# Second-sweep causal masking moved from TensorE to GpSimd, with a four-slot probability ring and paired PV groups

A Trainium2 kernel in raw Bass, reviewed for correctness before it was run.

## The reference

~~~python
import numpy as np
import jax
import jax.numpy as jnp
def _softmax(x, axis=-1):
    return jax.nn.softmax(x, axis=axis)
def _gelu(x):
    return jax.nn.gelu(x, approximate=True)
def _silu(x):
    return jax.nn.silu(x)
def _sigmoid(x):
    return jax.nn.sigmoid(x)
def _layernorm(x, axis=-1, eps=1e-05):
    m = jnp.mean(x, axis=axis, keepdims=True)
    v = jnp.var(x, axis=axis, keepdims=True)
    return (x - m) / jnp.sqrt(v + eps)
def _scatter_add(tgt, idx, src, axis=0):
    return tgt.at[idx].add(src)
def _segment_sum(src, seg, n):
    return jax.ops.segment_sum(src, seg, n)
kernel_name = 'mk_macaron_d1_jaxref_r8_602ba0'
def setup_inputs(seed: int=0):
    np.random.seed(seed)
    _w = jnp.asarray
    def _L0_attn_setup():
        import jax, jax.numpy as jnp
        import numpy as np
        N_EMBD = 128
        N_HEAD = 16
        HEAD_DIM = N_EMBD // N_HEAD
        LATENT_DIM = N_EMBD // 2
        B, T = (4, 256)
        key = jax.random.key(seed)
        ks = jax.random.split(key, 5)
        def init(k, fan_in, fan_out):
            bound = 1.0 / np.sqrt(fan_in)
            return jax.random.uniform(k, (fan_in, fan_out), jnp.float32, -bound, bound)
        return {'x': jax.random.normal(ks[0], (B, T, N_EMBD), jnp.float32), 'Wc_down': init(ks[1], N_EMBD, LATENT_DIM), 'Wq_up': init(ks[2], LATENT_DIM, N_EMBD), 'Wkv_up': init(ks[3], LATENT_DIM, 2 * HEAD_DIM), 'Wc_proj': init(ks[4], N_EMBD, N_EMBD)}
    _L0_attn_in = _L0_attn_setup()
    def _L0_ffn_setup():
        import jax, jax.numpy as jnp
        import numpy as np
        B, N, D = (4, 256, 128)
        SPARSITY = 0.01
        key = jax.random.key(seed)
        k1, k2, k3 = jax.random.split(key, 3)
        x = jax.random.normal(k1, (B, N, D), dtype=jnp.float32)
        spatial = jax.random.normal(k2, (D, D), dtype=jnp.float32) * 0.02
        freq = jnp.fft.fft(spatial, axis=-1)
        k = int(D * SPARSITY)
        mag = jnp.abs(freq)
        kth = jax.lax.top_k(mag, k)[0][:, -1:]
        w_sparse = jnp.where(mag >= kth, freq, 0.0 + 0j)
        bias = jax.random.normal(k3, (D,), dtype=jnp.float32) * 0.01
        return {'x': x, 'w_freq_real': jnp.real(w_sparse).astype(jnp.float32), 'w_freq_imag': jnp.imag(w_sparse).astype(jnp.float32), 'bias': bias}
    _L0_ffn_in = _L0_ffn_setup()
    _d = {'L0_attn_x': _L0_attn_in['x'], 'L0_attn_Wc_down': _L0_attn_in['Wc_down'], 'L0_attn_Wq_up': _L0_attn_in['Wq_up'], 'L0_attn_Wkv_up': _L0_attn_in['Wkv_up'], 'L0_attn_Wc_proj': _L0_attn_in['Wc_proj'], 'L0_ffn_w_freq_real': _L0_ffn_in['w_freq_real'], 'L0_ffn_w_freq_imag': _L0_ffn_in['w_freq_imag'], 'L0_ffn_bias': _L0_ffn_in['bias']}
    _x0 = _d['L0_attn_x']
    _d['L0_attn_x'] = jax.random.normal(jax.random.fold_in(jax.random.key(seed), 1), (4, 1024, 128), dtype=_x0.dtype)
    del _x0
    return _d
def reference(L0_attn_x, L0_attn_Wc_down, L0_attn_Wq_up, L0_attn_Wkv_up, L0_attn_Wc_proj, L0_ffn_w_freq_real, L0_ffn_w_freq_imag, L0_ffn_bias):
    def _L0_attn_ref(x, Wc_down, Wq_up, Wkv_up, Wc_proj):
        import jax, jax.numpy as jnp
        import numpy as np
        N_EMBD = 128
        N_HEAD = 16
        HEAD_DIM = N_EMBD // N_HEAD
        LATENT_DIM = N_EMBD // 2
        B, T = (4, 256)
        Bsz, Tlen, C = x.shape
        latent = x @ Wc_down
        q = (latent @ Wq_up).reshape(Bsz, Tlen, N_HEAD, HEAD_DIM)
        kv = latent @ Wkv_up
        k, v = (kv[..., :HEAD_DIM], kv[..., HEAD_DIM:])
        scale = 1.0 / np.sqrt(HEAD_DIM)
        att = jnp.einsum('bthd,bsd->bhts', q, k) * scale
        causal = jnp.tril(jnp.ones((Tlen, Tlen), dtype=bool))
        att = jnp.where(causal[None, None], att, -jnp.inf)
        att = jax.nn.softmax(att, axis=-1)
        y = jnp.einsum('bhts,bsd->bthd', att, v).reshape(Bsz, Tlen, C)
        return y @ Wc_proj
    def _L0_ffn_ref(x, w_freq_real, w_freq_imag, bias):
        import jax, jax.numpy as jnp
        import numpy as np
        B, N, D = (4, 256, 128)
        SPARSITY = 0.01
        w = jax.lax.complex(w_freq_real, w_freq_imag)
        x_freq = jnp.fft.fft(x, axis=-1)
        y_freq = jnp.einsum('bnd,do->bno', x_freq, w)
        y = jnp.real(jnp.fft.ifft(y_freq, axis=-1))
        return y + bias
    x = L0_attn_x
    x = x + 0.5 * _L0_ffn_ref(_layernorm(x, axis=-1), L0_ffn_w_freq_real, L0_ffn_w_freq_imag, L0_ffn_bias)
    x = x + _L0_attn_ref(_layernorm(x, axis=-1), L0_attn_Wc_down, L0_attn_Wq_up, L0_attn_Wkv_up, L0_attn_Wc_proj)
    x = x + 0.5 * _L0_ffn_ref(_layernorm(x, axis=-1), L0_ffn_w_freq_real, L0_ffn_w_freq_imag, L0_ffn_bias)
    return x
_drawn_inputs = setup_inputs
def setup_inputs(seed=0):
    import zlib
    import numpy as np
    out = dict(_drawn_inputs(seed))
    spreads = {}
    factors = {'L0_attn_Wc_down': 4.031,
     'L0_attn_Wq_up': 8.0,
     'L0_attn_Wkv_up': 3.8,
     'L0_attn_Wc_proj': 3.942,
     'L0_ffn_bias': 6.128}
    for name, (base, spread) in spreads.items():
        noise = np.random.default_rng([zlib.crc32(name.encode()), seed]).standard_normal(out[name].shape)
        drawn = base * np.exp(spread * noise) if base else spread * noise
        out[name] = jnp.asarray(drawn.astype(out[name].dtype))
    for name, factor in factors.items():
        out[name] = (out[name] * factor).astype(out[name].dtype)
    return out
~~~

## The kernel before

This version passed the check below.

Parts that the change does not touch are left out, as marked.

~~~python
from contextlib import ExitStack
import numpy as np
import concourse.bass as bass
from concourse import mybir
B, T, D = 4, 1024, 128
HEADS, HD, LATENT = 16, 8, 64
P = 128
BLK = 512
BLOCKS = B * T // BLK
TILES = BLK // P
GH = 4
GROUPS = HEADS // GH
UNITS = B * GROUPS
BODIES = UNITS // 2
PARTS = 3
ROWS = PARTS * PARTS * HD
ROWS_ALL = 96
NT = T // P
TAIL_S1 = 5
LEAD = 15
PRO_AHEAD, EPI_BEHIND = 3, 2
PAUSES = {"proj": 2, "ffn": 2, "q": 2, "kv": 1}
POST_TICKS, JOB_TICKS = 1, 2
EPS = 1e-5
RSQRT_BITS = float(0x5F3759DF)
SCALE = 1.0 / float(np.sqrt(HD))
HIDE = -1e38
C_ID, C_COS, C_SIN, C_NSIN, C_CAUSAL, C_ALL = 0, 128, 256, 384, 512, 640
def constants():
    c = np.zeros((P, C_ALL), np.float64)
    j = np.arange(P)
    turn = 2 * np.pi * (np.outer(j, j) % P) / P
    c[:, C_ID:C_ID + P] = np.eye(P)
    c[:, C_COS:C_COS + P] = np.cos(turn)
    c[:, C_SIN:C_SIN + P] = np.sin(turn)
    c[:, C_NSIN:C_NSIN + P] = -np.sin(turn)
    c[:, C_CAUSAL:C_CAUSAL + P] = np.where(j[:, None] > j[None, :], HIDE, 0.0)
    return c.astype(np.float32)
def sweep1_tiles():
    out = []
    for tb in range(NT):
        keys = P * (tb + 1)
        for lo in range(0, keys, 512):
            width = min(512, keys - lo)
            heads = min(512 // width, GH // 2 if tb == 0 else GH)
            out += [(tb, lo, width, h, heads, lo + width == keys) for h in range(0, GH, heads)]
    return out
S1 = sweep1_tiles()
N1 = len(S1)
S1_BANKS = 3
assert N1 % S1_BANKS == 0 and LEAD % S1_BANKS == 0
def s1_cost(tile):
    return 67 + tile[2] * tile[4] / 0.96
def groups_of(k):
    out = []
    for c in range(2):
        for i in range(4 * c + 4):
            first = max(0, P * i - 512 * c)
            out.append((k, c, i, 512 - first, first))
    return out
DVE_COST = {"ln1a": 2000, "ln1b": 600, "ln2b": 600, "ln3b": 600, "ffn": 3200, "proj": 3200, "ffn3": 600,
            "q": 1400, "kv": 1000, "sel": 600, "mT": 250, "max": 800}
def body_schedule(pro, epi, s1_units):
    s1 = [(u, n) for u, lo, hi in s1_units for n in range(lo, hi)]
    done = {n: u for n, (u, t) in enumerate(s1) if t == N1 - 1}
    groups = groups_of(0) + groups_of(1)
    jobs = [(5, "sel00"), (14, "sel01"), (18, "sel10")]
    dos = []
# ... lines 69 to 77 left out
    total = 2 * sum(s1_cost(t) for t in S1) + sum(cost(n) for _, n in jobs + dos) + 2 * (
        DVE_COST["max"] + DVE_COST["mT"])
    work = sum(g[3] for g in groups)
    out, at, n_s1, n_st, spent = [], 0, 0, 0, 0.0
    tail = TAIL_S1 if len(s1_units) > 1 else 0
    running, since, pause = None, 0, 0
    def emit(kind, name):
        nonlocal spent
        out.append((kind, name))
        if kind != "job":
            spent += cost(name)
    for s, g in enumerate(groups):
        w = g[3]
        per = 1 if w > 256 else 2
        tiles = [(s, n_st + n, n * per, per) for n in range(GH // per)]
        n_st += len(tiles)
        for n, t in enumerate(tiles):
            out.append(("st", g, t))
            since += 1
            if running and since >= POST_TICKS:
                emit("post", running)
                pause = PAUSES.get(running, 0)
                running, since = None, 0
            elif not running and since >= JOB_TICKS + pause and jobs and jobs[0][0] <= s:
                running, since = jobs.pop(0)[1], 0
                emit("job", running)
            upto = (at + w * (n + 1) / len(tiles)) / work * total
            while n_s1 < len(s1) - tail and spent < upto:
                out.append(("s1", n_s1, s1[n_s1]))
                spent += s1_cost(S1[s1[n_s1][1]])
                if n_s1 in done:
                    out.append(("max", done[n_s1]))
                    spent += DVE_COST["max"]
                    jobs.insert(0, (s, f"mT{done[n_s1]}"))
                    since, pause = min(since, JOB_TICKS - 3), 0
                n_s1 += 1
        at += w
        if s:
            out.append(("pv", s - 1, groups[s - 1]))
        while dos and dos[0][0] <= s:
            emit("do", dos.pop(0)[1])
    if running:
        emit("post", running)
    last = [("s1", n, s1[n]) for n in range(n_s1, len(s1))]
    assert not any(n in done for n in range(n_s1, len(s1))) and not jobs and not dos
    out += last[:1] + [("pv", len(groups) - 1, groups[-1])] + last[1:3]
    out += [("job", "sel11"), ("post", "sel11")] + last[3:]
    return out
def macaron_program(nc, x, w_down, w_q, w_kv, w_proj, w_real, w_imag, bias, consts, out):
    f32, bf16 = mybir.dt.float32, mybir.dt.bfloat16
    i32 = mybir.dt.int32
    ALU, ACT, AX = mybir.AluOpType, mybir.ActivationFunctionType, mybir.AxisListType
    x_blk = x.rearrange("b (h n p) c -> (b h) p n c", n=TILES, p=P)
    out_blk = out.rearrange("b (h n p) c -> (b h) p n c", n=TILES, p=P)
    def dram(name, shape, dt):
        return nc.dram_tensor(name, shape, dt, kind="Internal").ap()
    q_dram = dram("q_parts_dram", [B, GROUPS, PARTS, HD * GH, T], bf16)
    k_dram = dram("k_rows_dram", [B, PARTS, PARTS, HD, T], bf16)
    v_dram = dram("v_dram", [B, P, T // P, 32], f32)
    x1_dram = dram("x1_dram", [BLOCKS, P, TILES * D], f32)
    y_dram = dram("y_dram", [B, T, D], f32)
    y_blk = y_dram.rearrange("b (h n p) c -> (b h) p n c", n=TILES, p=P)
    ctx = ExitStack()
    with ctx:
        def sb(name, shape, dt=f32):
            return ctx.enter_context(nc.sbuf_tensor(name, shape, dt))
        def bank(name):
            return ctx.enter_context(nc.psum_tensor(name, [P, 512], f32))
        def sem(name):
            return ctx.enter_context(nc.semaphore(name))
        const = sb("const", [P, C_ALL])
        ident, cos, sin, nsin = (const[:, c:c + P] for c in (C_ID, C_COS, C_SIN, C_NSIN))
        ident16 = sb("ident16", [P, P], bf16)
        causal16 = sb("causal16", [P, P], bf16)
        wr, wi = sb("wr", [P, D]), sb("wi", [P, D])
        wd, wq, wkv = sb("wd", [P, LATENT]), sb("wq", [LATENT, D]), sb("wkv", [LATENT, 2 * HD])
        wp = sb("wp", [P, D])
        bias_half = sb("bias_half", [P, D])
        bias_in = sb("bias_in", [P, D])
        ab = sb("ab", [P, 2 * D])
        mask_in = sb("mask_in", [P, 2 * P])
        m_half = sb("m_half", [P, D])
        wdT = sb("wdT", [LATENT, P])
        w_dq, w_dkv = sb("w_dq", [P, D]), sb("w_dkv", [P, 2 * HD])
        q1 = sb("q1", [ROWS_ALL, 2, GH, T], bf16)
        q2 = sb("q2", [ROWS_ALL, 2, GH, T], bf16)
        k1 = sb("k1", [ROWS_ALL, 2, T], bf16)
        k2 = sb("k2", [ROWS_ALL, 2, T], bf16)
        v1 = sb("v1", [P, 2, T // P, 32])
        probs = sb("probs", [P, 3, GH, 512])
        o_sb = sb("o_sb", [P, 512])
        rec = sb("rec", [P, TILES, GH])
        y_sb = sb("y_sb", [P, 2, T // P, GH * HD])
        mx = sb("mx", [P, 2, GH, NT])
        mx_pair = sb("mx_pair", [P, 2, 2, GH, NT // 2])
        m_rest = sb("m_rest", [P, GH * NT])
        m_parts = sb("m_parts", [P, PARTS, GH * NT], bf16)
        mT = sb("mT", [PARTS * GH * NT, P], bf16)
        def twice(name, shape, dt=f32):
            return [sb(f"{name}{m}", shape, dt) for m in range(2)]
        x_sb, xb, x1, z1, z2 = (twice(n, [P, TILES, D]) for n in ("x_sb", "xb", "x1", "z1", "z2"))
        z1T, z2T = twice("z1T", [P, BLK]), twice("z2T", [P, BLK])
        q_parts, q_rest = twice("q_parts", [P, PARTS, BLK], bf16), twice("q_rest", [P, BLK])
        k_cols, k_rest = twice("k_cols", [P, TILES, PARTS, HD], bf16), twice("k_rest", [P, TILES, HD])
        k_parts = twice("k_parts", [PARTS * HD, BLK], bf16)
        v_out = twice("v_out", [P, TILES, 32])
        y_last = twice("y_last", [P, TILES, D])
        x1_in, x2, x2b, z3, out_sb = (
            twice(n, [P, TILES, D]) for n in ("x1_in", "x2", "x2b", "z3", "out_sb"))
        y_in = sb("y_in", [P, TILES, D])
# ... lines 188 to 192 left out
                rstd[n, m], var_eps[n, m] = sb(f"rstd{n}{m}", [P, TILES]), sb(f"var_eps{n}{m}", [P, TILES])
                guess_bits[n, m] = sb(f"guess_bits{n}{m}", [P, TILES], i32)
                newton[n, m] = sb(f"newton{n}{m}", [P, 2, TILES])
        cell = sb("cell", [P, 2])
        dve_dot, act_dot = sb("dve_dot", [1, 64]), sb("act_dot", [1, 64])
        st = [bank(f"st{n}") for n in range(3)]
        s1p = [bank(f"s1p{n}") for n in range(3)]
        o_ps = bank("o_ps")
        misc = bank("misc")
        misc_of = [misc, o_ps]
        (init_done, x1_ready, q_ready, k_ready, v_ready, pro_stored, out_ready, out_stored,
         y_ready, y_stored, mT_ready) = (sem(n) for n in (
             "init_done", "x1_ready", "q_ready", "k_ready", "v_ready", "pro_stored", "out_ready",
             "out_stored", "y_ready", "y_stored", "mT_ready"))
        w_loaded, wp_loaded, z_ready, m_ready, s1_free, kc_ready = (sem(n) for n in (
            "w_loaded", "wp_loaded", "z_ready", "m_ready", "s1_free", "kc_ready"))
        misc_free = [sem(f"misc_free{n}") for n in range(2)]
        s1_loaded = [sem(f"s1_loaded{n}") for n in range(2)]
        s2_loaded = [sem(f"s2_loaded{n}") for n in range(2)]
        exp_done, o_taken = sem("exp_done"), sem("o_taken")
        misc_act, st_ready, pv_done, act_start, act_chain = (sem(n) for n in (
            "misc_act", "st_ready", "pv_done", "act_start", "act_chain"))
        misc_dve, s1_ready, xb_ready, x2b_ready, q1_ready, chain = (
            sem(n) for n in ("misc_dve", "s1_ready", "xb_ready",
                             "x2b_ready", "q1_ready", "chain"))
        dve_start, bias_loaded = sem("dve_start"), sem("bias_loaded")
        x_loaded = [sem(f"x_loaded{n}") for n in range(2)]
        x1_loaded = [sem(f"x1_loaded{n}") for n in range(2)]
        y_loaded = sem("y_loaded")
        x_seen, x2_seen, q2_ready = (sem(n) for n in ("x_seen", "x2_seen", "q2_ready"))
        mv_ready, rstd_ready, pool_chain = sem("mv_ready"), sem("rstd_ready"), sem("pool_chain")
        block = ctx.enter_context(nc.Block())
        def counter():
            counts = {}
            def seen(s, n=1):
                key = s.name
                counts[key] = (s, counts.get(key, (s, 0))[1] + n)
                return counts[key][1]
            def settle(eng):
                for s, n in counts.values():
                    eng.sem_inc(s, -n)
                counts.clear()
            return seen, settle
        BODY_KINDS = [
            (0, 2, True, False, [(1, LEAD, N1), (2, 0, N1), (3, 0, LEAD)], 2),
            (2, 5, True, True, [(1, LEAD, N1), (2, 0, N1), (3, 0, LEAD)], 2),
            (5, 6, False, True, [(1, LEAD, N1), (2, 0, N1), (3, 0, LEAD)], 2),
            (6, 7, False, True, [(1, LEAD, N1), (2, 0, N1), (3, 0, LEAD)], 1),
            (7, 8, False, True, [(1, LEAD, N1)], 0),
        ]
        def run_bodies(eng, body):
            for first, end, pro, epi, s1_units, loads in BODY_KINDS:
                schedule = body_schedule(pro, epi, s1_units)
                if end - first > 1:
                    with eng.Fori(first, end) as i:
                        body(i, pro, epi, schedule, loads)
                else:
                    body(first, pro, epi, schedule, loads)
        def ahead_schedule():
            out = [("do", "ln1a"), ("do", "ln1b"), ("job", "zT"), ("post", "zT"), ("job", "ffn"), ("post", "ffn")]
            todo = [("do", "ln2b")]
            for name in ("z2T", "q", "kv", "kT"):
                todo += [("job", name), ("post", name)]
            tiles = [(0, n) for n in range(N1)] + [(1, n) for n in range(LEAD)]
            for n, (u, t) in enumerate(tiles):
                out.append(("s1", n, (u, t)))
                if n == N1 - 1:
                    out += [("max", 0)]
                if n == N1 + 4:
                    out += [("job", "mT0"), ("post", "mT0")]
                if n % 4 == 3 and todo:
                    out.append(todo.pop(0))
            return out + todo
        PRO_PAIR = ["ln1a", "ln1b", "zT", "ffn", "ln2b", "z2T", "q", "kv", "kT"]
        EPI_PAIR = ["y_lastT", "proj", "ln3b", "z3T", "ffn3"]
        JOBS = {"zT", "ffn", "z2T", "q", "kv", "kT", "y_lastT", "proj", "z3T", "ffn3"}
        @block.sync
        def _(sp):
            seen, settle = counter()
# ... lines 272 to 293 left out
            def load_q(dst, half, m, done):
                src = q_dram[bass.ds(half // 2, 1), bass.ds((half % 2) * 2 + m, 1)]
                sp.dma_start(dst[0:ROWS, m, :, :].rearrange("p h t -> p (h t)"),
                             src.rearrange("o g a (d h) t -> (o g a d) (h t)", h=GH).unsqueeze(0)
                             .broadcast_to([PARTS, PARTS * HD, GH * T])).then_inc(done, 16)
            def load_k(dst, m, half, done):
                sp.dma_start(dst[0:ROWS, m, :],
# ... lines 301 to 417 left out
            sp.wait_ge(out_stored, seen(out_stored, 32))
        @block.tensor
        def _(pe):
            seen, settle = counter()
            mm = nc.tensor.matmul
            pe.wait_ge(w_loaded, seen(w_loaded, 6 * 16))
            mm(misc[:, 0:P], wr[:, :], cos, start=True, stop=False)
            mm(misc[:, 0:P], wi[:, :], sin, start=False, stop=True)
            mm(misc[:, P:2 * P], wi[:, :], cos, start=True, stop=False)
            mm(misc[:, P:2 * P], wr[:, :], nsin, start=False, stop=True)
            nc.tensor.transpose(misc[0:LATENT, 2 * P:3 * P], wd[:, :], ident).then_inc(misc_dve, 1)
            pe.wait_ge(misc_free[0], seen(misc_free[0]))
            mm(misc[:, 0:P], ab[:, 0:P], cos, start=True, stop=False)
            mm(misc[:, 0:P], ab[:, P:2 * P], nsin, start=False, stop=True)
            mm(misc[:, P:2 * P], wdT[:, :], wq[:, :], start=True, stop=True)
            mm(misc[:, 2 * P:2 * P + 2 * HD], wdT[:, :], wkv[:, :], start=True, stop=True
               ).then_inc(misc_dve, 1)
            pe.wait_ge(misc_free[0], seen(misc_free[0]))
            settle(pe)
            def transposes(src, m, done):
                for n in range(TILES):
                    last = nc.tensor.transpose(misc_of[m][:, n * P:(n + 1) * P], src[:, n, :], ident)
                last.then_inc(done, 1)
            def by_tile(lhs, rhs, width, m, done):
                for n in range(TILES):
                    last = mm(misc_of[m][:, n * width:(n + 1) * width], lhs[:, n * P:(n + 1) * P], rhs,
                              start=True, stop=True)
                last.then_inc(done, 1)
            in_use = [False, False]
            def free(m=0):
                if in_use[m]:
                    pe.wait_ge(misc_free[m], seen(misc_free[m]))
                in_use[m] = False
            def job(name, m=0):
                free(m)
                in_use[m] = True
                if name in ("zT", "z2T", "z3T"):
                    pe.wait_ge(z_ready, seen(z_ready))
                    transposes({"zT": z1, "z2T": z2, "z3T": z3}[name][m], m, misc_act)
                elif name == "yT":
                    pe.wait_ge(y_loaded, seen(y_loaded, 16))
                    transposes(y_in, m, misc_act)
                elif name == "y_lastT":
                    transposes(y_last[m], m, misc_act)
                elif name == "ffn":
                    by_tile(z1T[m], m_half[:, :], D, m, misc_dve)
                elif name == "ffn3":
                    by_tile(z3T[m], m_half[:, :], D, m, misc_dve)
                elif name == "proj":
                    by_tile(yT[m], wp[:, :], D, m, misc_dve)
                elif name == "q":
                    mm(misc_of[m][:, :], w_dq[:, :], z2T[m][:, :], start=True, stop=True
                       ).then_inc(misc_act, 1)
                elif name == "kv":
                    by_tile(z2T[m], w_dkv[:, :], 2 * HD, m, misc_act)
                elif name == "kT":
                    pe.wait_ge(kc_ready, seen(kc_ready))
                    for n in range(TILES):
                        last = nc.tensor.transpose(
                            misc_of[m][:, :].bitcast(bf16)[0:PARTS * HD, n * P:(n + 1) * P],
                            k_cols[m][:, n, :, :].rearrange("p a d -> p (a d)"), ident16[:, :])
                    last.then_inc(misc_act, 1)
                elif name[:2] == "mT":
                    pe.wait_ge(m_ready, seen(m_ready))
                    nc.tensor.transpose(misc[:, 0:64].bitcast(bf16)[0:PARTS * GH * NT, :],
                                        m_parts[:, :, :].rearrange("p a n -> p (a n)"), ident16[:, :]
                                        ).then_inc(misc_dve, 1)
                elif name[:3] == "sel":
                    pe.wait_ge(o_taken, seen(o_taken))
                    for n in range(TILES):
                        last = nc.tensor.transpose(misc[:, n * P:(n + 1) * P],
                                                   o_sb[:, n * P:(n + 1) * P], ident)
                    last.then_inc(misc_dve, 1)
            def sweep1(n, u, t):
                tb, lo, width, h0, heads, diagonal = S1[t]
                m = u % 2
                if t == 0:
                    pe.wait_ge(s1_loaded[m], seen(s1_loaded[m], 32))
                pe.wait_ge(s1_free, seen(s1_free))
                ps = s1p[n % 3]
                for e in range(heads):
                    last = mm(ps[:, e * width:(e + 1) * width], q1[:, m, h0 + e, P * tb:P * tb + P],
                              k1[:, m, lo:lo + width], start=True, stop=not diagonal)
                    if diagonal:
                        last = mm(ps[:, (e + 1) * width - P:(e + 1) * width], causal16[:, :],
                                  ident16[:, :], start=False, stop=True)
                last.then_inc(s1_ready, 1)
            def in_pairs(names):
                for name in names:
                    for m in range(2):
                        if name in JOBS:
                            job(name, m)
                free(0)
                free(1)
                settle(pe)
            in_pairs(PRO_PAIR)
            pe.wait_ge(wp_loaded, 16)
            pe.sem_inc(s1_free, 3)
            for item in ahead_schedule():
                if item[0] == "s1":
                    sweep1(item[1], *item[2])
                elif item[0] == "job":
                    job(item[1])
            settle(pe)
            def body(i, pro, epi, schedule, loads):
                group_of = [item[2][0] for item in schedule if item[0] == "st"]
                exps = 0
                for item in schedule:
                    if item[0] == "st":
                        _, (k, c, ki, w, first), (s, n, h0, per) = item
                        if c == 0 and ki == 0 and h0 == 0:
                            pe.wait_ge(s2_loaded[k], seen(s2_loaded[k], 64))
                        if n - 2 > exps:
                            pe.wait_ge(exp_done, seen(exp_done, n - 2 - exps))
                            exps = n - 2
                        for e in range(per):
                            last = mm(st[n % 3][:, e * w:(e + 1) * w], k2[:, k, P * ki:P * ki + P],
                                      q2[:, k, h0 + e, 512 * c + first:512 * c + 512],
                                      start=True, stop=ki < 4 * c)
                            if ki >= 4 * c:
                                last = mm(st[n % 3][:, e * w:e * w + P], ident16[:, :], causal16[:, :],
                                          start=False, stop=True)
                        last.then_inc(st_ready, 1)
                    elif item[0] == "s1":
                        sweep1(item[1], *item[2])
                    elif item[0] == "pv":
                        _, s, (k, c, ki, w, first) = item
                        upto = sum(g <= s for g in group_of)
                        if upto > exps:
                            pe.wait_ge(exp_done, seen(exp_done, upto - exps))
                            exps = upto
                        for h in range(GH):
                            last = mm(o_ps[32 * h:32 * h + 32, first:512], v1[:, k, ki, :],
                                      probs[:, s % 3, h, 0:w], start=(ki == 0), stop=(ki == 4 * c + 3))
                        last.then_inc(pv_done, 1)
                    elif item[0] == "job":
                        job(item[1])
                settle(pe)
            run_bodies(pe, body)
            in_pairs(EPI_PAIR)
        @block.scalar
        def _(act):
            seen, settle = counter()
            copy = nc.scalar.copy
            act.wait_ge(act_start, seen(act_start, 16))
            dots = [0]
            def dot(s):
                dots[0] = (dots[0] + 1) % 64
                copy(act_dot[:, dots[0]:dots[0] + 1], cell[0:1, 0:1]).then_inc(s, 1)
            def zeros(t):
                copy(t[64:96, :, :, :].rearrange("p m h t -> p (m h t)"),
                     cell[64:96, 0:1].broadcast_to([32, 2 * GH * T])).then_inc(act_chain, 1)
                act.wait_ge(act_chain, seen(act_chain))
            zeros(q2)
            def post(name, m=0):
                bank_ = misc_of[m]
                if name in ("zT", "z2T", "z3T", "yT", "y_lastT"):
                    act.wait_ge(misc_act, seen(misc_act))
                    dst = {"zT": z1T, "z2T": z2T, "z3T": z3T, "yT": yT, "y_lastT": yT}[name][m]
                    copy(dst[:, :], bank_[:, :]).then_inc(misc_free[m], 1)
                elif name == "q":
                    act.wait_ge(misc_act, seen(misc_act))
                    copy(q_parts[m][:, 0, :], bank_[:, :]).then_inc(q1_ready, 1)
                elif name == "kv":
                    act.wait_ge(misc_act, seen(misc_act))
                    copy(v_out[m][:, :, 0:HD],
                         bank_[:, 0:TILES * 2 * HD].rearrange("p (n c) -> p n c", c=2 * HD)[:, :, HD:]
                         ).then_inc(q1_ready, 1)
                    dot(v_ready)
                elif name == "kT":
                    act.wait_ge(misc_act, seen(misc_act))
                    copy(k_parts[m][:, :], bank_[:, :].bitcast(bf16)[0:PARTS * HD, 0:BLK]
                         ).then_inc(misc_free[m], 1)
                    dot(k_ready)
            for name in PRO_PAIR:
                for m in range(2):
                    post(name, m)
                if name == "zT":
                    zeros(q1)
                    dot(init_done)
            for item in ahead_schedule():
                if item[0] == "post":
                    post(item[1])
            settle(act)
            act.sem_inc(pv_done, 3)
            def body(i, pro, epi, schedule, loads):
                for item in schedule:
                    if item[0] == "st":
                        _, (k, c, ki, w, first), (s, n, h0, per) = item
                        if h0 == 0:
                            act.wait_ge(pv_done, s + 1)
                        act.wait_ge(st_ready, seen(st_ready))
                        nc.scalar.activation(
                            probs[:, s % 3, h0:h0 + per, 0:w],
                            st[n % 3][:, 0:per * w].rearrange("p (e w) -> p e w", e=per),
                            ACT.Exp, scale=SCALE).then_inc(exp_done, 1)
                    elif item[0] == "pv":
                        _, s, (k, c, ki, w, first) = item
                        if ki == 4 * c + 3:
                            act.wait_ge(pv_done, s + 4)
                            copy(o_sb[:, :], o_ps[:, :]).then_inc(o_taken, 1)
                    elif item[0] == "post":
                        post(item[1])
                seen(pv_done, 24)
                settle(act)
            run_bodies(act, body)
            for name in EPI_PAIR:
                for m in range(2):
                    post(name, m)
        @block.vector
        def _(dve):
            seen, settle = counter()
            v = nc.vector
            def linked(ins):
                ins.then_inc(chain, 1)
                dve.wait_ge(chain, seen(chain))
            dots = [0]
            def dot(s):
                dots[0] = (dots[0] + 1) % 64
                v.memset(dve_dot[:, dots[0]:dots[0] + 1], 0.0).then_inc(s, 1)
            def statistics(src, ln, first_done, second_done):
                for n in range(TILES):
                    ins = v.bn_stats(stats[ln][:, n, :], src[:, n, :])
                    if n == 0 and first_done is not None:
                        ins.then_inc(first_done, 1)
                    if n == 1 and second_done is not None:
                        ins.then_inc(second_done, 1)
                linked(ins)
# ... lines 646 to 659 left out
            def flat(t):
                return t[:, :, :].rearrange("p n c -> p (n c)")
            def do(name, m=0):
                if name == "ln1a":
                    dve.wait_ge(x_loaded[m], seen(x_loaded[m], 16))
# ... lines 665 to 669 left out
                elif name == "ln3b":
                    normalise(x2[m], z3[m], (3, m))
            def post(name, m=0, last_body=None):
                bank_ = misc_of[m]
                if name == "ffn":
# ... lines 675 to 703 left out
                elif name[:2] == "mT":
                    dve.wait_ge(misc_dve, seen(misc_dve))
                    v.tensor_copy(mT[:, :], misc[:, 0:64].bitcast(bf16)[0:PARTS * GH * NT, :]
                                  ).then_inc(misc_free[m], 1)
                    dot(mT_ready)
                elif name[:3] == "sel":
                    k, c = int(name[3]), int(name[4])
                    dve.wait_ge(misc_dve, seen(misc_dve))
                    sums = misc[:, :].rearrange("p (n h e) -> p n h e", n=TILES, h=GH)
                    linked(v.reciprocal(rec[:, :, :], sums[:, :, :, HD]))
                    dst = y_sb[:, k, TILES * c:TILES * c + TILES, :]
                    if last_body is not None:
                        group = 2 * (last_body % 2) + k
                        dst = y_last[c][:, :, GH * HD * group:GH * HD * (group + 1)]
                    v.tensor_tensor(
                        dst.rearrange("p n (h d) -> p n h d", h=GH),
                        sums[:, :, :, 0:HD], rec[:, :, :].unsqueeze(3).broadcast_to([P, TILES, GH, HD]),
                        ALU.mult).then_inc(misc_free[m], 1)
                    if c == 1:
                        dot(y_ready)
            def sweep1_max(n, u, t):
                tb, lo, width, h0, heads, diagonal = S1[t]
                dst = mx[:, u % 2, h0:h0 + heads, tb] if tb < NT // 2 else (
                    mx_pair[:, u % 2, lo // 512, h0:h0 + heads, tb - NT // 2])
                dve.wait_ge(s1_ready, seen(s1_ready))
                v.tensor_reduce(dst, s1p[n % 3][:, 0:heads * width].rearrange("p (e w) -> p e w", e=heads),
# ... lines 730 to 743 left out
            def take(item, last_body=None):
                if item[0] == "s1":
                    sweep1_max(item[1], *item[2])
                elif item[0] == "max":
                    max_parts(item[1])
                elif item[0] == "do":
                    do(item[1])
                elif item[0] == "post":
                    post(item[1], last_body=last_body)
            dve.wait_ge(bias_loaded, seen(bias_loaded, 16))
            linked(v.tensor_scalar(bias_half[:, :], bias_in[:, :], 0.5, None, ALU.mult))
            for m in range(2):
                do("ln1a", m)
            v.memset(v_out[0][:, :, :], 0.0)
            linked(v.memset(v_out[1][:, :, :], 0.0))
# ... lines 759 to 763 left out
            for m in range(2):
                do("ln1b", m)
            dve.wait_ge(misc_dve, seen(misc_dve))
            v.tensor_scalar(m_half[:, :], misc[:, 0:P], 0.5 / D, None, ALU.mult)
# ... lines 768 to 772 left out
            dve.wait_ge(dve_start, seen(dve_start, 32))
            v.tensor_copy(ident16[:, :], mask_in[:, 0:P])
            linked(v.tensor_copy(causal16[:, :], mask_in[:, P:2 * P]))
            dot(init_done)
            for name in PRO_PAIR[2:]:
                for m in range(2):
                    do(name, m)
                    post(name, m)
            for item in ahead_schedule():
                take(item)
# ... lines 783 to 788 left out
            for name in EPI_PAIR:
                for m in range(2):
                    do(name, m)
                    post(name, m)
        @block.gpsimd
        def _(pool):
            seen, settle = counter()
# ... lines 796 to 802 left out
            def inverse_deviation(ln):
                pool.wait_ge(mv_ready, seen(mv_ready))
                a, b = newton[ln][:, 0, :], newton[ln][:, 1, :]
                for n in range(3):
                    if n:
                        pool.wait_ge(pool_chain, seen(pool_chain))
                    g.tensor_tensor(a, rstd[ln][:, :], rstd[ln][:, :], ALU.mult).then_inc(pool_chain, 1)
                    pool.wait_ge(pool_chain, seen(pool_chain))
                    g.tensor_tensor(b, a, var_eps[ln][:, :], ALU.mult).then_inc(pool_chain, 1)
                    pool.wait_ge(pool_chain, seen(pool_chain))
                    g.tensor_scalar(a, b, -0.5, 1.5, ALU.mult, ALU.add).then_inc(pool_chain, 1)
                    pool.wait_ge(pool_chain, seen(pool_chain))
                    g.tensor_tensor(rstd[ln][:, :], rstd[ln][:, :], a, ALU.mult
                                    ).then_inc(rstd_ready if n == 2 else pool_chain, 1)
            def work(name, m=0):
                if name == "ln1a":
                    pool.wait_ge(x_seen, seen(x_seen))
                    with_bias(xb[m], x_sb[m], xb_ready)
                    inverse_deviation((1, m))
                elif name == "ffn":
                    inverse_deviation((2, m))
                elif name == "q":
                    pool.wait_ge(q2_ready, seen(q2_ready))
                    g.tensor_tensor(q_parts[m][:, 2, :], q_rest[m][:, :], q_parts[m][:, 1, :], ALU.subtract
                                    ).then_inc(q_ready, 1)
                elif name == "proj":
                    pool.wait_ge(x2_seen, seen(x2_seen))
                    with_bias(x2b[m], x2[m], x2b_ready)
                    inverse_deviation((3, m))
            for name in PRO_PAIR:
                for m in range(2):
                    work(name, m)
            for item in ahead_schedule():
                if item[0] in ("do", "post"):
                    work(item[1])
            settle(pool)
            def body(i, pro, epi, schedule, loads):
                for item in schedule:
                    if item[0] in ("do", "post"):
                        work(item[1])
                settle(pool)
            run_bodies(pool, body)
            for name in EPI_PAIR:
                for m in range(2):
                    work(name, m)
def kernel(L0_attn_x, L0_attn_Wc_down, L0_attn_Wq_up, L0_attn_Wkv_up, L0_attn_Wc_proj,
           L0_ffn_w_freq_real, L0_ffn_w_freq_imag, L0_ffn_bias):
    import concourse.bacc as bacc
    from concourse.bass_utils import run_bass_kernel_spmd
    nc = bacc.Bacc("TRN2", target_bir_lowering=False, num_devices=1)
    given = dict(x=L0_attn_x, w_down=L0_attn_Wc_down, w_q=L0_attn_Wq_up, w_kv=L0_attn_Wkv_up,
                 w_proj=L0_attn_Wc_proj, w_real=L0_ffn_w_freq_real, w_imag=L0_ffn_w_freq_imag,
                 bias=L0_ffn_bias, consts=constants())
    arrays, args = {}, []
    for name, a in given.items():
        a = np.ascontiguousarray(a)
        arrays[f"in_{name}"] = a
        args.append(nc.dram_tensor(f"in_{name}", a.shape, mybir.dt.from_np(a.dtype),
                                   kind="ExternalInput").ap())
    args.append(nc.dram_tensor("out", (B, T, D), mybir.dt.float32, kind="ExternalOutput").ap())
# ... lines 863 to 866 left out
~~~

## The change

The change takes the causal mask of the second attention sweep off TensorE. Diagonal score blocks are exponentiated unmasked, and GpSimd then zeroes the hidden entries in `probs` with `affine_select` before the PV matmuls read them. To hide the extra stage, `probs` grows to `PROBS = 4` slots and PV groups are issued in pairs. `body_begun`, `masked` and the `o_copied` counter order the new hand-offs.

~~~diff
--- before.py
+++ after.py
@@ -15,9 +15,10 @@
 PARTS = 3
 ROWS = PARTS * PARTS * HD
 ROWS_ALL = 96
 NT = T // P
-TAIL_S1 = 5
+TAIL_S1 = 6
+PROBS = 4
 LEAD = 15
 PRO_AHEAD, EPI_BEHIND = 3, 2
 PAUSES = {"proj": 2, "ffn": 2, "q": 2, "kv": 1}
 POST_TICKS, JOB_TICKS = 1, 2
@@ -111,18 +112,18 @@
                     jobs.insert(0, (s, f"mT{done[n_s1]}"))
                     since, pause = min(since, JOB_TICKS - 3), 0
                 n_s1 += 1
         at += w
-        if s:
-            out.append(("pv", s - 1, groups[s - 1]))
+        if s and s % 2 == 0:
+            out += [("pv", s - 2, groups[s - 2]), ("pv", s - 1, groups[s - 1])]
         while dos and dos[0][0] <= s:
             emit("do", dos.pop(0)[1])
     if running:
         emit("post", running)
     last = [("s1", n, s1[n]) for n in range(n_s1, len(s1))]
     assert not any(n in done for n in range(n_s1, len(s1))) and not jobs and not dos
-    out += last[:1] + [("pv", len(groups) - 1, groups[-1])] + last[1:3]
-    out += [("job", "sel11"), ("post", "sel11")] + last[3:]
+    out += last[:3] + [("pv", n, groups[n]) for n in range(len(groups) - 2, len(groups))] + last[3:5]
+    out += [("job", "sel11"), ("post", "sel11")] + last[5:]
     return out
 def macaron_program(nc, x, w_down, w_q, w_kv, w_proj, w_real, w_imag, bias, consts, out):
     f32, bf16 = mybir.dt.float32, mybir.dt.bfloat16
     i32 = mybir.dt.int32
@@ -163,9 +164,9 @@
         q2 = sb("q2", [ROWS_ALL, 2, GH, T], bf16)
         k1 = sb("k1", [ROWS_ALL, 2, T], bf16)
         k2 = sb("k2", [ROWS_ALL, 2, T], bf16)
         v1 = sb("v1", [P, 2, T // P, 32])
-        probs = sb("probs", [P, 3, GH, 512])
+        probs = sb("probs", [P, PROBS, GH, 512])
         o_sb = sb("o_sb", [P, 512])
         rec = sb("rec", [P, TILES, GH])
         y_sb = sb("y_sb", [P, 2, T // P, GH * HD])
         mx = sb("mx", [P, 2, GH, NT])
@@ -209,8 +210,9 @@
         misc_free = [sem(f"misc_free{n}") for n in range(2)]
         s1_loaded = [sem(f"s1_loaded{n}") for n in range(2)]
         s2_loaded = [sem(f"s2_loaded{n}") for n in range(2)]
         exp_done, o_taken = sem("exp_done"), sem("o_taken")
+        body_begun, masked = sem("body_begun"), sem("masked")
         misc_act, st_ready, pv_done, act_start, act_chain = (sem(n) for n in (
             "misc_act", "st_ready", "pv_done", "act_start", "act_chain"))
         misc_dve, s1_ready, xb_ready, x2b_ready, q1_ready, chain = (
             sem(n) for n in ("misc_dve", "s1_ready", "xb_ready",
@@ -443,8 +445,13 @@
                     last = mm(misc_of[m][:, n * width:(n + 1) * width], lhs[:, n * P:(n + 1) * P], rhs,
                               start=True, stop=True)
                 last.then_inc(done, 1)
             in_use = [False, False]
+            copies = [0]
+            def o_copied(upto):
+                if upto > copies[0]:
+                    pe.wait_ge(o_taken, seen(o_taken, upto - copies[0]))
+                    copies[0] = upto
             def free(m=0):
                 if in_use[m]:
                     pe.wait_ge(misc_free[m], seen(misc_free[m]))
                 in_use[m] = False
@@ -482,9 +489,9 @@
                     nc.tensor.transpose(misc[:, 0:64].bitcast(bf16)[0:PARTS * GH * NT, :],
                                         m_parts[:, :, :].rearrange("p a n -> p (a n)"), ident16[:, :]
                                         ).then_inc(misc_dve, 1)
                 elif name[:3] == "sel":
-                    pe.wait_ge(o_taken, seen(o_taken))
+                    o_copied(2 * int(name[3]) + int(name[4]) + 1)
                     for n in range(TILES):
                         last = nc.tensor.transpose(misc[:, n * P:(n + 1) * P],
                                                    o_sb[:, n * P:(n + 1) * P], ident)
                     last.then_inc(misc_dve, 1)
@@ -521,8 +528,10 @@
             settle(pe)
             def body(i, pro, epi, schedule, loads):
                 group_of = [item[2][0] for item in schedule if item[0] == "st"]
                 exps = 0
+                copies[0] = 0
+                pe.sem_inc(body_begun, 1)
                 for item in schedule:
                     if item[0] == "st":
                         _, (k, c, ki, w, first), (s, n, h0, per) = item
                         if c == 0 and ki == 0 and h0 == 0:
@@ -532,12 +541,9 @@
                             exps = n - 2
                         for e in range(per):
                             last = mm(st[n % 3][:, e * w:(e + 1) * w], k2[:, k, P * ki:P * ki + P],
                                       q2[:, k, h0 + e, 512 * c + first:512 * c + 512],
-                                      start=True, stop=ki < 4 * c)
-                            if ki >= 4 * c:
-                                last = mm(st[n % 3][:, e * w:e * w + P], ident16[:, :], causal16[:, :],
-                                          start=False, stop=True)
+                                      start=True, stop=True)
                         last.then_inc(st_ready, 1)
                     elif item[0] == "s1":
                         sweep1(item[1], *item[2])
                     elif item[0] == "pv":
@@ -545,11 +551,15 @@
                         upto = sum(g <= s for g in group_of)
                         if upto > exps:
                             pe.wait_ge(exp_done, seen(exp_done, upto - exps))
                             exps = upto
+                        if ki >= 4 * c:
+                            pe.wait_ge(masked, seen(masked))
+                        if ki == 0:
+                            o_copied(2 * k + c)
                         for h in range(GH):
                             last = mm(o_ps[32 * h:32 * h + 32, first:512], v1[:, k, ki, :],
-                                      probs[:, s % 3, h, 0:w], start=(ki == 0), stop=(ki == 4 * c + 3))
+                                      probs[:, s % PROBS, h, 0:w], start=(ki == 0), stop=(ki == 4 * c + 3))
                         last.then_inc(pv_done, 1)
                     elif item[0] == "job":
                         job(item[1])
                 settle(pe)
@@ -598,24 +608,24 @@
             for item in ahead_schedule():
                 if item[0] == "post":
                     post(item[1])
             settle(act)
-            act.sem_inc(pv_done, 3)
+            act.sem_inc(pv_done, PROBS)
             def body(i, pro, epi, schedule, loads):
                 for item in schedule:
                     if item[0] == "st":
                         _, (k, c, ki, w, first), (s, n, h0, per) = item
                         if h0 == 0:
                             act.wait_ge(pv_done, s + 1)
                         act.wait_ge(st_ready, seen(st_ready))
                         nc.scalar.activation(
-                            probs[:, s % 3, h0:h0 + per, 0:w],
+                            probs[:, s % PROBS, h0:h0 + per, 0:w],
                             st[n % 3][:, 0:per * w].rearrange("p (e w) -> p e w", e=per),
                             ACT.Exp, scale=SCALE).then_inc(exp_done, 1)
                     elif item[0] == "pv":
                         _, s, (k, c, ki, w, first) = item
                         if ki == 4 * c + 3:
-                            act.wait_ge(pv_done, s + 4)
+                            act.wait_ge(pv_done, s + 1 + PROBS)
                             copy(o_sb[:, :], o_ps[:, :]).then_inc(o_taken, 1)
                     elif item[0] == "post":
                         post(item[1])
                 seen(pv_done, 24)
@@ -835,11 +845,23 @@
             for item in ahead_schedule():
                 if item[0] in ("do", "post"):
                     work(item[1])
             settle(pool)
+            def mask_diagonal(s):
+                block = probs[:, s % PROBS, :, 0:P]
+                g.affine_select(block, block, pattern=[[0, GH], [1, P]], compare_op=ALU.is_ge, fill=0.0,
+                                base=0, channel_multiplier=-1).then_inc(masked, 1)
             def body(i, pro, epi, schedule, loads):
+                tiles = 0
+                pool.wait_ge(body_begun, seen(body_begun))
                 for item in schedule:
-                    if item[0] in ("do", "post"):
+                    if item[0] == "st":
+                        _, (k, c, ki, w, first), (s, n, h0, per) = item
+                        tiles += 1
+                        if ki >= 4 * c and h0 + per == GH:
+                            pool.wait_ge(exp_done, tiles)
+                            mask_diagonal(s)
+                    elif item[0] in ("do", "post"):
                         work(item[1])
                 settle(pool)
             run_bodies(pool, body)
             for name in EPI_PAIR:
~~~

## The check

The check is the build for the chip, then a run in the instruction-level simulator with its race detector on. The run must end, and the outputs must be finite and agree with the reference within bounds. The ways it can end:

A. it passes
B. a data race: two accesses to the same memory (SBUF, PSUM or DRAM) that nothing orders, a PSUM bank conflict among them
C. a semaphore race: a wait that different increments can meet, or an increment or clear that is not ordered with a wait and can change what the wait sees
D. deadlock or hang: instructions wait on each other for ever, whether the build finds the cycle, the simulator stops, or the run times out
E. NaN or inf turns up in an output or on the way
F. wrong values: finite, but they differ from the reference by more than the check allows
G. a read of memory that was never written or still holds another tile's data, or an access out of bounds
H. the build refuses the kernel: no space, an operand or instruction that the hardware rules do not allow, or a check of the builder such as low-precision accumulation
I. the chip stops the program with an error

## The review, before the run

**Exponential before the mask (least trusted).** The old code added `causal16` (`HIDE = -1e38`) to the score in PSUM, so a hidden entry came out of `ACT.Exp` as 0. Now `ACT.Exp, scale=SCALE` runs over the whole diagonal block first.

The row maximum folded into the scores is still the causal one. `sweep1` keeps `mm(... causal16 ..., ident16 ...)` on diagonal tiles. Nothing therefore bounds a hidden key's score by that maximum.

Magnitudes, with layernormed input of std 1:
- Latent std is 4.031·0.577 ≈ 2.33.
- q std is 8·0.577·2.33 ≈ 10.7, and k std is 3.8·0.577·2.33 ≈ 5.1.
- A scaled score over 8 dims has std about 55.

For query 0 the maximum is its own score, so the exponent at key p is s(0,p) − s(0,0), with std about 77. fp32 exp overflows above 88.7, which is roughly one entry in eight. With 127 hidden keys, 16 heads and 4 batches, inf in `probs` is certain, starting with the first diagonal group.

`affine_select` later replaces those entries with 0.0. If it is a true select, final outputs would still be right. The inf is nevertheless the result of an instruction and sits in SBUF, so a finiteness check on intermediate results stops there.

**Mask geometry.** `pattern=[[0, GH], [1, P]]` with `channel_multiplier=-1` keeps j − p ≥ 0. Column 0 of a diagonal group is query P·ki, so this matches the old mask. Columns past P are all visible. Safe.

**exp_done.** ACT increments it once per tile. Pool waits for the absolute `tiles` after the group's last tile (`h0 + per == GH`). PE subtracts the body's total in `settle(pe)`. The last group is diagonal, so PE has waited for its `masked` first, and every Pool wait is over. Next-trip Pool waits sit behind `body_begun`, which PE raises after the subtraction. Safe.

**masked and body_begun.** There are 8 diagonal groups per unit, so 16 increments and 16 waits per body, in the same order. `body_begun` is raised once by PE and taken back once by Pool. PE cannot raise it again until Pool has passed its wait. Safe.

**probs ring.** `act.sem_inc(pv_done, PROBS)` with `act.wait_ge(pv_done, s + 1)` means pv(s−4) is done before slot s % 4 is rewritten. pv on a diagonal group follows its mask through `masked`. The closing `seen(pv_done, 24)` follows a wait for 28. Safe.

**Pairing and deadlock.** Before st(s), PE has issued at least pv(s−3), while exp(s) needs only pv(s−4). Masks appear in the schedule before the pv that needs them. Pool's other waits follow DVE items at or before the same place in the schedule. No cycle found.

**o_ps and o_sb.** Chunks start at s = 0, 4, 12 and 16, all even, so no pair straddles a chunk. `o_copied(2 * k + c)` holds the restarting matmul behind ACT's copy. `sel` waits for one copy more, giving 4 in total per body. The final pv of each of the first three chunks keeps its old schedule position and that of the last chunk does not come earlier, so `sel` still reads `o_sb` before the next copy.

**PSUM.** `st` banks are reused after exps reach n − 2. Each score matmul is now a complete group with `start=True, stop=True`. PV heads use separate 32-partition quadrants; the Trainium skill's PSUM page gives the zero region as bank times quadrants written. Safe.

**Tail.** `TAIL_S1 = 6` splits 3 / 2 / 1 around the last two PVs and `sel11`. None of those six is a unit's last tile, because LEAD is 15 and N1 is 39. The last body has tail 0. Safe.

**Space and operands.** `probs` grows by 8 KiB to 32 KiB per partition, for a total near 170 KiB. `affine_select` touches only SBUF in fp32, which GpSimd may access.

Chances: A 0.27, B 0.04, C 0.03, D 0.04, E 0.54, F 0.03, G 0.01, H 0.03, I 0.01.
Forecast: E.

## The result

The version produced NaN or inf.

~~~text
NonfiniteError: dt.float32@st0_set:[[512, 128], [1, 512]]_acted has 17 nonfinite elements, 0.02593994140625%
~~~

## The repair

A later version passed the same check. Against the failing version:

~~~diff
--- before.py
+++ after.py
@@ -205,19 +205,18 @@
          y_ready, y_stored, mT_ready) = (sem(n) for n in (
              "init_done", "x1_ready", "q_ready", "k_ready", "v_ready", "pro_stored", "out_ready",
              "out_stored", "y_ready", "y_stored", "mT_ready"))
         w_loaded, wp_loaded, z_ready, m_ready, s1_free, kc_ready = (sem(n) for n in (
             "w_loaded", "wp_loaded", "z_ready", "m_ready", "s1_free", "kc_ready"))
         misc_free = [sem(f"misc_free{n}") for n in range(2)]
         s1_loaded = [sem(f"s1_loaded{n}") for n in range(2)]
         s2_loaded = [sem(f"s2_loaded{n}") for n in range(2)]
         exp_done, o_taken = sem("exp_done"), sem("o_taken")
-        body_begun, masked = sem("body_begun"), sem("masked")
         misc_act, st_ready, pv_done, act_start, act_chain = (sem(n) for n in (
             "misc_act", "st_ready", "pv_done", "act_start", "act_chain"))
         misc_dve, s1_ready, xb_ready, x2b_ready, q1_ready, chain = (
             sem(n) for n in ("misc_dve", "s1_ready", "xb_ready",
                              "x2b_ready", "q1_ready", "chain"))
         dve_start, bias_loaded = sem("dve_start"), sem("bias_loaded")
         x_loaded = [sem(f"x_loaded{n}") for n in range(2)]
         x1_loaded = [sem(f"x1_loaded{n}") for n in range(2)]
         y_loaded = sem("y_loaded")
@@ -524,42 +523,42 @@
                 if item[0] == "s1":
                     sweep1(item[1], *item[2])
                 elif item[0] == "job":
                     job(item[1])
             settle(pe)
             def body(i, pro, epi, schedule, loads):
                 group_of = [item[2][0] for item in schedule if item[0] == "st"]
                 exps = 0
                 copies[0] = 0
-                pe.sem_inc(body_begun, 1)
                 for item in schedule:
                     if item[0] == "st":
                         _, (k, c, ki, w, first), (s, n, h0, per) = item
                         if c == 0 and ki == 0 and h0 == 0:
                             pe.wait_ge(s2_loaded[k], seen(s2_loaded[k], 64))
                         if n - 2 > exps:
                             pe.wait_ge(exp_done, seen(exp_done, n - 2 - exps))
                             exps = n - 2
                         for e in range(per):
                             last = mm(st[n % 3][:, e * w:(e + 1) * w], k2[:, k, P * ki:P * ki + P],
                                       q2[:, k, h0 + e, 512 * c + first:512 * c + 512],
-                                      start=True, stop=True)
+                                      start=True, stop=ki < 4 * c)
+                            if ki >= 4 * c:
+                                last = mm(st[n % 3][:, e * w:e * w + P], ident16[:, :], causal16[:, :],
+                                          start=False, stop=True)
                         last.then_inc(st_ready, 1)
                     elif item[0] == "s1":
                         sweep1(item[1], *item[2])
                     elif item[0] == "pv":
                         _, s, (k, c, ki, w, first) = item
                         upto = sum(g <= s for g in group_of)
                         if upto > exps:
                             pe.wait_ge(exp_done, seen(exp_done, upto - exps))
                             exps = upto
-                        if ki >= 4 * c:
-                            pe.wait_ge(masked, seen(masked))
                         if ki == 0:
                             o_copied(2 * k + c)
                         for h in range(GH):
                             last = mm(o_ps[32 * h:32 * h + 32, first:512], v1[:, k, ki, :],
                                       probs[:, s % PROBS, h, 0:w], start=(ki == 0), stop=(ki == 4 * c + 3))
                         last.then_inc(pv_done, 1)
                     elif item[0] == "job":
                         job(item[1])
                 settle(pe)
@@ -840,33 +839,21 @@
                     with_bias(x2b[m], x2[m], x2b_ready)
                     inverse_deviation((3, m))
             for name in PRO_PAIR:
                 for m in range(2):
                     work(name, m)
             for item in ahead_schedule():
                 if item[0] in ("do", "post"):
                     work(item[1])
             settle(pool)
-            def mask_diagonal(s):
-                block = probs[:, s % PROBS, :, 0:P]
-                g.affine_select(block, block, pattern=[[0, GH], [1, P]], compare_op=ALU.is_ge, fill=0.0,
-                                base=0, channel_multiplier=-1).then_inc(masked, 1)
             def body(i, pro, epi, schedule, loads):
-                tiles = 0
-                pool.wait_ge(body_begun, seen(body_begun))
                 for item in schedule:
-                    if item[0] == "st":
-                        _, (k, c, ki, w, first), (s, n, h0, per) = item
-                        tiles += 1
-                        if ki >= 4 * c and h0 + per == GH:
-                            pool.wait_ge(exp_done, tiles)
-                            mask_diagonal(s)
-                    elif item[0] in ("do", "post"):
+                    if item[0] in ("do", "post"):
                         work(item[1])
                 settle(pool)
             run_bodies(pool, body)
             for name in EPI_PAIR:
                 for m in range(2):
                     work(name, m)
 def kernel(L0_attn_x, L0_attn_Wc_down, L0_attn_Wq_up, L0_attn_Wkv_up, L0_attn_Wc_proj,
            L0_ffn_w_freq_real, L0_ffn_w_freq_imag, L0_ffn_bias):
     import concourse.bacc as bacc
~~~

## Which parts matter

Each of these was run through the same check:

- only the part of the repair at lines 533 to 533 (from `pe.sem_inc(body_begun, 1)`) of the failing version: produced NaN or inf, as before
- only the part of the repair at lines 545 to 545 (from `start=True, stop=True)`) of the failing version: passed the check
- only the part of the repair at lines 555 to 556 (from `if ki >= 4 * c:`) of the failing version: produced NaN or inf, as before
- only the part of the repair at lines 849 to 863 (from `def mask_diagonal(s):`) of the failing version: produced NaN or inf, as before

## Why

The fault is the line `start=True, stop=True)` in the score loop of `body`, together with the removal of the `causal16` matmul that followed it. The exponential now runs on scores that nothing bounds from above.

Every score matmul of the second sweep writes one of the three `st` banks. In the earlier version, a diagonal tile (`ki >= 4 * c`) then got `ident16` times `causal16` accumulated on top. `causal16` holds `HIDE = -1e38` where the key index exceeds the query index. `ACT.Exp` with `scale=SCALE` saw about -3.5e37 there and gave 0.

In the failing version ScalarE exponentiates the unmasked scores first. `mask_diagonal` writes zeros only after it has waited on `exp_done`, so the large values already exist in `probs` by then.

The row maximum gives no protection. It comes from `sweep1`, which still adds `causal16` on diagonal tiles, so it covers only the visible keys of each query. The lines that fold it into the second sweep are left out. A visible key therefore has an exponent of at most about 0, while a hidden key may lie far above the maximum. Query 0 of a sequence is the most exposed, since its maximum is its own single score. With the inputs scaled up by `factors`, differences above about 88.7 occur, and fp32 exp overflows.

The message fits this. It names `st0` with the suffix `_acted`, which matches the activation that reads `st[n % 3]`. Its pattern covers 128 × 512 = 65536 elements, and 17 / 65536 is the printed 0.02593994140625%. The first group has `w` = 512, so `per` = 1, and it takes tiles 0 to 3. Tiles 0 and 3 of that group use `st[0]` at full width. The message does not say which tile or which trip of the body stopped the run.

The runs of parts decide the cure. Restoring only `stop=ki < 4 * c` and the following `causal16` matmul passed. With that, hidden scores are near -1e38 before the exponential and become 0, so the infinity itself is gone and not merely the report of it.

The other three parts of the repair that were run each still produced NaN or inf:
- removing `pe.sem_inc(body_begun, 1)`;
- removing the wait on `masked`;
- removing `mask_diagonal` and the Pool lines that call it.

They clear away a second mask that became redundant. The passing part was run with `mask_diagonal`, `masked` and `body_begun` still in place, so those hand-offs pass the check and are not at fault. `PROBS = 4`, the paired PV groups, `o_copied` and `TAIL_S1 = 6` remain in the repaired version and are not at fault either.

The evidence does not settle whether the final output would have been right had the run continued. That depends on `affine_select` discarding the infinities as a true select, and no run reached that answer.

## On a chip

Nothing shown settles harm on a chip. By the code, `probs` would hold whatever the chip's Exp gives for an overflowing argument until `mask_diagonal` overwrites it, and PE waits on `masked` before reading a diagonal group. If the select discards its input, the output would be unharmed. If that value is infinity and the select were computed arithmetically, infinity times zero would put NaN into the PV sums.

## The review in hindsight

The forecast and the cause were both right. The deciding step was to compare what the maximum covers with what the exponential now sees: "Nothing therefore bounds a hidden key's score by that maximum." It was then backed with magnitudes taken from `factors`. The review also kept apart a correct final output and a non-finite intermediate result, which is why it chose E over F.

The wording was a little firmer than the working allowed. "inf in `probs` is certain, starting with the first diagonal group" rests on Gaussian spreads for query 0, which make an overflow somewhere very likely but do not prove it or place it in the first group. The message is consistent with the first group but does not identify it.

The clean verdicts on `masked`, `body_begun` and `exp_done` hold up: the run that restored only the `causal16` matmul kept all three and passed.

## What to carry to other kernels

When a mask moves from before an exponential to after it, check what bounds the argument at masked positions: a maximum taken over visible entries says nothing about hidden ones. Work the exponent out with the real input scales against fp32's limit near 88.7, and look first at the rows with the fewest visible entries. A later overwrite with zero does not help under a check that inspects the exponential's own result. Either keep the mask ahead of the exponential or bound every entry that enters it.
